# Scratch placement for the sum-of-squares passes, a deeper exponent ring, and an earlier, split first-norm schedule

A Trainium2 kernel in Tile, reviewed for correctness before it was run.

## The reference

~~~python
import numpy as np
import jax
import jax.numpy as jnp
def _softmax(x, axis=-1):
    return jax.nn.softmax(x, axis=axis)
def _gelu(x):
    return jax.nn.gelu(x, approximate=True)
def _silu(x):
    return jax.nn.silu(x)
def _sigmoid(x):
    return jax.nn.sigmoid(x)
def _layernorm(x, axis=-1, eps=1e-05):
    m = jnp.mean(x, axis=axis, keepdims=True)
    v = jnp.var(x, axis=axis, keepdims=True)
    return (x - m) / jnp.sqrt(v + eps)
def _scatter_add(tgt, idx, src, axis=0):
    return tgt.at[idx].add(src)
def _segment_sum(src, seg, n):
    return jax.ops.segment_sum(src, seg, n)
kernel_name = 'mk_seq_preln_d1_jaxref_r4_9ed6d1'
def setup_inputs(seed: int=0):
    np.random.seed(seed)
    _w = jnp.asarray
    def _L0_attn_setup():
        import jax, jax.numpy as jnp
        import numpy as np
        DIM = 256
        HEADS = 16
        DIM_HEAD = 64
        DIM_INNER = HEADS * DIM_HEAD
        def rms_norm(x, gamma):
            eps = 1e-12
            norm = jnp.maximum(jnp.linalg.norm(x, axis=-1, keepdims=True), eps)
            return x / norm * x.shape[-1] ** 0.5 * (gamma + 1.0)
        key = jax.random.key(seed)
        k1, k2, k3 = jax.random.split(key, 3)
        x = jax.random.normal(k1, (2, 512, DIM), dtype=jnp.float32)
        gamma = jnp.zeros((DIM,), dtype=jnp.float32)
        w_qkv = jax.random.normal(k2, (DIM, DIM_INNER * 3), dtype=jnp.float32) * DIM ** (-0.5)
        w_out = jax.random.normal(k3, (DIM_INNER, DIM), dtype=jnp.float32) * DIM_INNER ** (-0.5)
        return {'x': x, 'gamma': gamma, 'w_qkv': w_qkv, 'w_out': w_out}
    _L0_attn_in = _L0_attn_setup()
    def _L0_ffn_setup():
        import jax, jax.numpy as jnp
        import numpy as np
        NUM_EXPERTS = 8
        TOP_K = 2
        key = jax.random.key(seed)
        ks = jax.random.split(key, 4)
        B, S, H, F = (4, 1024, 256, 1024)
        x = jax.random.normal(ks[0], (B, S, H), dtype=jnp.float32)
        router_w = jax.random.normal(ks[1], (H, NUM_EXPERTS), dtype=jnp.float32) * 0.02
        w1 = jax.random.normal(ks[2], (H, F), dtype=jnp.float32) * 0.02
        b1 = jnp.zeros((F,), dtype=jnp.float32)
        w2 = jax.random.normal(ks[3], (F, H), dtype=jnp.float32) * 0.02
        b2 = jnp.zeros((H,), dtype=jnp.float32)
        return {'x': x, 'router_w': router_w, 'w1': w1, 'b1': b1, 'w2': w2, 'b2': b2}
    _L0_ffn_in = _L0_ffn_setup()
    _d = {'L0_attn_x': _L0_attn_in['x'], 'L0_attn_gamma': _L0_attn_in['gamma'], 'L0_attn_w_qkv': _L0_attn_in['w_qkv'], 'L0_attn_w_out': _L0_attn_in['w_out'], 'L0_ffn_router_w': _L0_ffn_in['router_w'], 'L0_ffn_w1': _L0_ffn_in['w1'], 'L0_ffn_b1': _L0_ffn_in['b1'], 'L0_ffn_w2': _L0_ffn_in['w2'], 'L0_ffn_b2': _L0_ffn_in['b2']}
    _x0 = _d['L0_attn_x']
    _d['L0_attn_x'] = jax.random.normal(jax.random.fold_in(jax.random.key(seed), 1), (8, 512, 256), dtype=_x0.dtype)
    del _x0
    return _d
def reference(L0_attn_x, L0_attn_gamma, L0_attn_w_qkv, L0_attn_w_out, L0_ffn_router_w, L0_ffn_w1, L0_ffn_b1, L0_ffn_w2, L0_ffn_b2):
    def _L0_attn_ref(x, gamma, w_qkv, w_out):
        import jax, jax.numpy as jnp
        import numpy as np
        DIM = 256
        HEADS = 16
        DIM_HEAD = 64
        DIM_INNER = HEADS * DIM_HEAD
        def rms_norm(x, gamma):
            eps = 1e-12
            norm = jnp.maximum(jnp.linalg.norm(x, axis=-1, keepdims=True), eps)
            return x / norm * x.shape[-1] ** 0.5 * (gamma + 1.0)
        b, n, _ = x.shape
        scale = DIM_HEAD ** (-0.5)
        xn = rms_norm(x, gamma)
        qkv = xn @ w_qkv
        qkv = qkv.reshape(b, n, 3, HEADS, DIM_HEAD)
        qkv = jnp.transpose(qkv, (2, 0, 3, 1, 4))
        q, k, v = (qkv[0], qkv[1], qkv[2])
        q = q * scale
        sim = jnp.einsum('bhid,bhjd->bhij', q, k)
        attn = jax.nn.softmax(sim, axis=-1)
        out = jnp.einsum('bhij,bhjd->bhid', attn, v)
        out = jnp.transpose(out, (0, 2, 1, 3)).reshape(b, n, DIM_INNER)
        return out @ w_out
    def _L0_ffn_ref(x, router_w, w1, b1, w2, b2):
        import jax, jax.numpy as jnp
        import numpy as np
        NUM_EXPERTS = 8
        TOP_K = 2
        B, S, H = x.shape
        xt = x.reshape(-1, H)
        router_logits = jnp.matmul(xt, router_w)
        router_probs = jax.nn.softmax(router_logits, axis=-1)
        top_k_probs, top_k_indices = jax.lax.top_k(router_probs, TOP_K)
        top_k_probs = top_k_probs / jnp.sum(top_k_probs, axis=-1, keepdims=True)
        one_hot = jax.nn.one_hot(top_k_indices, NUM_EXPERTS, dtype=xt.dtype)
        combine = jnp.einsum('tk,tke->te', top_k_probs, one_hot)
        expert_out = jnp.matmul(jax.nn.gelu(jnp.matmul(xt, w1) + b1), w2) + b2
        out = expert_out * jnp.sum(combine, axis=-1, keepdims=True)
        return out.reshape(B, S, H)
    x = L0_attn_x
    x = x + _L0_attn_ref(_layernorm(x, axis=-1), L0_attn_gamma, L0_attn_w_qkv, L0_attn_w_out)
    x = x + _L0_ffn_ref(_layernorm(x, axis=-1), L0_ffn_router_w, L0_ffn_w1, L0_ffn_b1, L0_ffn_w2, L0_ffn_b2)
    return x
_drawn_inputs = setup_inputs
def setup_inputs(seed=0):
    import zlib
    import numpy as np
    out = dict(_drawn_inputs(seed))
    spreads = {'L0_attn_gamma': (0.0, 0.416), 'L0_ffn_b1': (0.0, 0.1), 'L0_ffn_b2': (0.0, 0.1)}
    factors = {'L0_ffn_router_w': 8.0}
    for name, (base, spread) in spreads.items():
        noise = np.random.default_rng([zlib.crc32(name.encode()), seed]).standard_normal(out[name].shape)
        drawn = base * np.exp(spread * noise) if base else spread * noise
        out[name] = jnp.asarray(drawn.astype(out[name].dtype))
    for name, factor in factors.items():
        out[name] = (out[name] * factor).astype(out[name].dtype)
    return out
~~~

## The kernel before

This version passed the check below.

~~~python
from contextlib import ExitStack
from math import log
import concourse.bass as bass
import concourse.tile as tile
from concourse import mybir
from concourse.bass import ts
from concourse.masks import make_identity
from concourse._compat import with_exitstack
F32 = mybir.dt.float32
F32R = mybir.dt.float32r
F16 = mybir.dt.float16
BF16 = mybir.dt.bfloat16
U32 = mybir.dt.uint32
AF = mybir.ActivationFunctionType
ALU = mybir.AluOpType
AX = mybir.AxisListType
PSUM = bass.MemoryType.PSUM
DRAM = bass.MemoryType.DRAM
HEADS = 16
DH = 64
LN_EPS = 1e-5
NORM_EPS = 1e-12
P = 128
LAG = 6
RING = 2
VW = 130
WARM = 80
EARLY = 6
HLB, HTB = 4, 6
XB = 4
class Ordered:
    def __init__(self, tc, engine, on=False):
        self.tc, self.engine, self.on, self.last = tc, engine, on, None
    def __getattr__(self, name):
        method = getattr(self.engine, name)
        def issue(*args, **kw):
            i = method(*args, **kw)
            if self.on:
                if self.last is not None:
                    self.tc.add_manual_dep(
                        i.ins, self.last.name,
                        mybir.DependencyInfo(
                            mybir.DependencyClass.NoSync, mybir.DependencyReason.DATA
                        ),
                        reason="order",
                    )
            self.last = i.ins
            return i
        return issue
class Core:
    def __init__(self, tc):
        nc = tc.nc
        self.tensor = Ordered(tc, nc.tensor, True)
        self.vector, self.scalar = Ordered(tc, nc.vector), Ordered(tc, nc.scalar)
        self.gpsimd, self.sync = Ordered(tc, nc.gpsimd), Ordered(tc, nc.sync)
    def keep_order(self, on):
        for e in (self.vector, self.scalar, self.gpsimd, self.sync):
            e.on = on
@with_exitstack
def preln_block(
    ctx: ExitStack,
    tc: tile.TileContext,
    x: bass.AP,
    gamma: bass.AP,
    w_qkv: bass.AP,
    w_out: bass.AP,
    router_w: bass.AP,
    w1: bass.AP,
    b1: bass.AP,
    w2: bass.AP,
    b2: bass.AP,
    out: bass.AP,
):
    nc = Core(tc)
    nc.keep_order(True)
    B, S, D = x.shape
    INNER = HEADS * DH
    NE = router_w.shape[1]
    NF = w1.shape[1] // P
    NT = S // P
    NC = D // P
    NP = HEADS // 2
    NTA = B * NT
    const = ctx.enter_context(tc.tile_pool(name="const", bufs=1))
    stat = ctx.enter_context(tc.tile_pool(name="stat", bufs=1))
    tiny = ctx.enter_context(tc.tile_pool(name="tiny", bufs=3))
    stage = ctx.enter_context(tc.tile_pool(name="stage", bufs=6))
    dram = ctx.enter_context(tc.tile_pool(name="dram", bufs=1, space=DRAM))
    xr = x.rearrange("b (t p) d -> b p t d", p=P)
    outr = out.rearrange("b (t p) d -> b p t d", p=P)
    xs = {}
    def load_x(b, queues=(nc.sync,)):
        xs[b] = const.tile([P, NT, D], F32, tag="x", name=f"x{b}", bufs=XB)
        for i, q in enumerate(queues):
            rows = ts(i, NT // len(queues))
            q.dma_start(out=xs[b][:, rows, :], in_=xr[b][:, rows, :])
    def staged(name, src, eng, shape=(NC, 512)):
        t = stage.tile([P, *shape], F32, tag="stage", name=name)
        eng.dma_start(out=t, in_=src)
        return t
    wqkv_r = w_qkv.rearrange("(c p) f -> p c f", p=P)
    load_x(0, (nc.sync, nc.scalar))
    gam = const.tile([P, NC], F32, name="gam")
    nc.sync.dma_start(out=gam, in_=gamma.rearrange("(c p) -> p c", p=P))
    raw = {}
    for name, off, eng in (
        ("q0", 0, nc.scalar), ("k0", INNER, nc.sync), ("v0", 2 * INNER, nc.sync),
        ("v1", 2 * INNER + 512, nc.sync), ("q1", 512, nc.sync), ("k1", INNER + 512, nc.sync),
    ):
        raw[name] = staged(f"w_{name}", wqkv_r[:, :, off : off + 512], eng)
    for b in range(1, XB):
        load_x(b)
    w_r = const.tile([P, NC, NE], F32, name="w_r")
    b_1 = const.tile([P, NF], F32, name="b_1")
    b_2 = const.tile([P, D], F32, name="b_2")
    def load_small():
        nc.sync.dma_start(out=w_r, in_=router_w.rearrange("(c p) e -> p c e", p=P))
        nc.sync.dma_start(out=b_1, in_=b1.rearrange("(c p) -> p c", p=P))
        nc.sync.dma_start(out=b_2, in_=b2.partition_broadcast(P))
    ident = const.tile([P, P], F32, name="ident")
    make_identity(tc.nc, ident)
    halves = const.tile([P, 2, NT], F32, name="halves")
    nc.vector.memset(halves[:, 0, :], -0.5)
    nc.vector.memset(halves[:, 1, :], 0.5)
    ones = const.tile([P, P], F32, name="ones")
    nc.vector.memset(ones, 1.0)
    gam1 = const.tile([P, NC], F32, name="gam1")
    first = const.tile([P, 1], F32, name="first")
    nc.scalar.activation(first, ones[:, 0:1], AF.Exp)
    wqk = [const.tile([P, NC, 2, INNER], F16, name=f"wqk{i}") for i in range(2)]
    wr = const.tile([P, NC, 2 * NE], F16, name="wr")
    w1s = const.tile([P, 2, NC, NF * P], F16, name="w1s")
    w2s = const.tile([P, 2, NF, D], F16, name="w2s")
    def split(hi, lo, src, f):
        nc.scalar.activation(hi, src, AF.Copy, scale=f)
        return lambda: nc.vector.scalar_tensor_tensor(lo, src, f, hi, ALU.mult, ALU.subtract)
    sums = {}
    def square(name, col, src, scale=1.0):
        junk = e_p.tile([P, 1024], BF16, tag="sq", name="junk", bufs=1)
        nc.scalar.activation(
            junk[:, 0 : src.shape[-1]], src, AF.Square, scale=scale,
            accum_out=sums[name][:, col[0], col[1] : col[1] + 1],
        )
    def new_sums(name, k, m):
        sums[name] = stat.tile([P, k, m], F32, name=f"sums_{name}")
    def total(name):
        _, k, m = sums[name].shape
        pn = bank("pn")
        nc.tensor.matmul(
            pn[:, 0 : k * m], ones, sums[name].rearrange("p k m -> p (k m)"), start=True, stop=True
        )
        return pn[:, 0 : k * m].rearrange("p (k m) -> p k m", m=m), [
            pn[:, 128 * i : 128 * i + k] for i in range(1, 4)
        ]
    def added(pn):
        nc.vector.tensor_reduce(pn[1][0], pn[0], AX.X, ALU.add)
        return pn[1][0]
    def powers(name, pn):
        v, (n, u, s) = nc.vector, pn[1]
        u, s = u.bitcast(U32), s.bitcast(U32)
        v.tensor_scalar(n, n, 1e-30, 1e36, ALU.max, ALU.min)
        v.tensor_scalar(u, n.bitcast(U32), 23, None, ALU.logical_shift_right)
        v.tensor_scalar(u, u, 3, None, ALU.add)
        v.tensor_scalar(u, u, 1, None, ALU.logical_shift_right)
        v.tensor_scalar(s, u, -1, 202, ALU.mult, ALU.add)
        out = stat.tile([P, n.shape[1]], U32, name=f"s_{name}")
        v.tensor_scalar(out, s, 23, None, ALU.logical_shift_left)
        return out.bitcast(F32), u, s
    def inverses(name, u, s):
        v = nc.vector
        v.tensor_scalar(s, u, 52, None, ALU.add)
        si = stat.tile(list(u.shape), U32, name=f"si_{name}")
        v.tensor_scalar(si, s, 23, None, ALU.logical_shift_left)
        return si.bitcast(F32)
    factors = {}
    def with_gamma(name, s):
        f = stat.tile([P, 2, NC], F32, name=f"f_{name}")
        for i in range(2):
            nc.vector.tensor_scalar(f[:, i, :], gam1, s[:, i : i + 1], None, ALU.mult)
        return f
    def find_qk(half, n2):
        v = nc.vector
        added(n2)
        s, u, z = powers(f"qk{half}", n2)
        factors["qk", half] = with_gamma(f"qk{half}", s)
        def rest():
            ab = stat.tile([P, 2], U32, name=f"ab_{half}")
            w = stat.tile([P, 1], U32, name=f"w_{half}")
            v.tensor_copy(w, u[:, 1:2])
            v.tensor_tensor(z[:, 0:1], u[:, 0:1], w, ALU.add)
            v.tensor_scalar(z[:, 0:1], z[:, 0:1], 101, 254, ALU.add, ALU.min)
            v.tensor_scalar(w, z[:, 0:1], 1, None, ALU.logical_shift_right)
            v.tensor_tensor(u[:, 0:1], z[:, 0:1], w, ALU.subtract)
            v.tensor_scalar(ab[:, 0:1], u[:, 0:1], 23, None, ALU.logical_shift_left)
            v.tensor_scalar(ab[:, 1:2], w, 23, None, ALU.logical_shift_left)
            factors["out", half] = ab.bitcast(F32)
        return rest
    def find_v(n2):
        added(n2)
        s, u, z = powers("v", n2)
        factors["v"] = with_gamma("v", s)
        factors["1/v"] = inverses("v", u, z)
    def find_o(n2):
        added(n2)
        factors["o"], u, z = powers("o", n2)
        si = inverses("o", u, z)
        f = stat.tile([P, 2], F32, name="f_o")
        nc.vector.tensor_tensor(f, si[:, 0:2], factors["1/v"], ALU.mult)
        factors["1/ov"], factors["1/r"] = f, si[:, 2:3]
    def find_w(n2):
        v = nc.vector
        m = added(n2)
        b2 = stat.tile([P, 1], F32, name="b2_w")
        v.tensor_scalar(m, m, 1e34, None, ALU.min)
        v.tensor_scalar(b2, m[:, 1:2], 2.0, None, ALU.mult)
        v.scalar_tensor_tensor(m[:, 1:2], m[:, 0:1], 512.0, b2, ALU.mult, ALU.add)
        s, u, z = powers("w", n2)
        si = inverses("w", u, z)
        f = stat.tile([P, 1], F32, name="f_w")
        v.tensor_tensor(f, si[:, 1:2], si[:, 2:3], ALU.mult)
        factors["w1"], factors["1/w1"] = s[:, 0:1], si[:, 0:1]
        factors["h"], factors["w2"], factors["1/hw2"] = s[:, 1:2], s[:, 2:3], f
    x2d = [dram.tile([P, NT, D], F32, tag=f"x2_{b}", name=f"x2_{b}") for b in range(B)]
    yTd = [dram.tile([P, NC, 2, S], F16, tag=f"yT_{b}", name=f"yT_{b}") for b in range(B)]
    comb = stat.tile([P, B, NT], F32, name="comb")
    with ExitStack() as att:
        work = att.enter_context(tc.tile_pool(name="work", bufs=1))
        e_p = att.enter_context(tc.tile_pool(name="e", bufs=3))
        hl_p = att.enter_context(tc.tile_pool(name="hl", bufs=HLB))
        o_p = att.enter_context(tc.tile_pool(name="o", bufs=2))
        ps_s = att.enter_context(tc.tile_pool(name="ps_s", bufs=2, space=PSUM))
        ps_o = att.enter_context(tc.tile_pool(name="ps_o", bufs=1, space=PSUM))
        ps_m = att.enter_context(tc.tile_pool(name="ps_m", bufs=3, space=PSUM))
        QK = [
            [work.tile([P, 2, S], F16, tag=f"{n}{r}", name=f"{n}{r}") for n in ("QT", "KT")]
            for r in range(RING)
        ]
        VT = [work.tile([P, HEADS, VW], F16, tag=f"VT{r}", name=f"VT{r}") for r in range(NT)]
        wv = [work.tile([P, NC, INNER], F16, name=f"wv{i}") for i in range(2)]
        wo = [work.tile([P, NP, D], F16, name=f"wo{i}") for i in range(2)]
        xnT, O, OT, po, hT = {}, {}, {}, {}, {}
        made = {}
        def done(*what):
            made[what] = made.get(what, 0) + 1
        def need(n, *what):
            assert made.get(what, 0) == n, (what, made.get(what))
        def bank(name):
            return ps_m.tile([P, S], F32, tag="pm", name=name)
        def part_qk(n, half, c):
            i = "qk".index(n)
            hi, lo = (w[:, c, i, ts(half, 512)] for w in wqk)
            return split(hi, lo, raw[f"{n}{half}"][:, c], factors["qk", half][:, i, c : c + 1])
        def squares(name, i, key):
            for c in range(NC):
                square(name, (i, c), raw[key][:, c, :], gam1[:, c : c + 1])
        def find(fn, *args):
            pn = total(args[-1])
            return None, lambda: fn(*args[:-1], pn)
        def find_rest(fn, *args):
            pn = total(args[-1])
            return None, lambda: fn(*args[:-1], pn)()
        def split_qk1(n, c):
            part_qk(n, 1, c)()
            done("wqk")
        def split_wv(c, j):
            cols = ts(j, 512)
            f = factors["v"][:, j, c : c + 1]
            split(wv[0][:, c, cols], wv[1][:, c, cols], raw[f"v{j}"][:, c, :], f)()
            done("wv", j)
        raw_o = {}
        def load_wo(j):
            wo_r = w_out.rearrange("(c p) d -> p c d", p=P)
            raw_o[j] = staged(f"w_o{j}", wo_r[:, ts(j, 4), :], nc.sync, (4, D))
        def square_wo(j):
            square("o", (j, 0), raw_o[j].rearrange("p c d -> p (c d)"))
        def square_wr():
            square("o", (2, 0), w_r.rearrange("p c e -> p (c e)"))
        def split_wo(k):
            j, c = divmod(k, 2)
            pairs = slice(2 * k, 2 * k + 2)
            split(
                wo[0][:, pairs, :], wo[1][:, pairs, :], raw_o[j][:, 2 * c : 2 * c + 2, :],
                factors["o"][:, j : j + 1],
            )()
            done("wo", j)
        def split_wr():
            split(wr[:, :, 0:NE], wr[:, :, NE : 2 * NE], w_r, factors["o"][:, 2:3])()
            done("wr")
        norm1, norm2 = {}, {}
        def sums1(b, t):
            if b not in norm1:
                norm1[b] = [tiny.tile([P, NT, 2], F32, tag="mv", name="mv")]
            stats = tiny.tile([P, 6], F32, tag="stats", name="stats")
            nc.vector.bn_stats(stats, xs[b][:, t, :])
            nc.vector.bn_aggr(norm1[b][0][:, t, :], stats)
        def scale1(b):
            g = nc.vector if b == 0 else nc.gpsimd
            mv = norm1[b][0]
            t = tiny.tile([P, 2, NT], F32, tag="pow1", name="pow1")
            rstd, norm = t[:, 0, :], t[:, 1, :]
            g.tensor_scalar(rstd, mv[:, :, 1], LN_EPS, None, ALU.add)
            g.tensor_scalar(norm, mv[:, :, 1], float(D), 1e-30, ALU.mult, ALU.max)
            nc.gpsimd.tensor_tensor(t, t, halves, ALU.pow)
            nm = tiny.tile([P, NT], F32, tag="nm1", name="nm1")
            g.tensor_scalar(nm, mv[:, :, 0], -1.0, None, ALU.mult)
            g.tensor_tensor(norm, norm, rstd, ALU.mult)
            g.tensor_scalar(norm, norm, NORM_EPS, float(D) ** -0.5, ALU.max, ALU.mult)
            norm1[b] = [nm, None, norm, rstd]
        def scale1_rest(b):
            norm, rstd = norm1[b][2:]
            nc.vector.reciprocal(norm, norm)
        def scale1_last(b):
            norm, rstd = norm1[b][2:]
            (nc.vector if b == 0 else nc.gpsimd).tensor_tensor(norm, norm, rstd, ALU.mult)
        xn = {}
        def normalize(norm, b, t, tag):
            if t == 0:
                pool, what = (stage, "stage") if (tag, b) != ("x", 0) else (e_p, "e")
                xn[tag, b] = pool.tile([P, NT, D], F32, tag=what, name=f"{tag}{b}")
            nm, _, sc = norm[b][:3]
            done("xn", tag, b)
            c = slice(t, t + 1)
            eng = nc.vector if (tag, b) == ("x", 0) else nc.gpsimd
            eng.tensor_scalar(
                xn[tag, b][:, t, :], xs[b][:, t, :], nm[:, c], sc[:, c], ALU.add, ALU.mult
            )
        def transpose_x(b, c):
            if c == 0:
                xnT[b] = work.tile([P, NC, 2, S], F16, tag="xnT", bufs=2, name=f"xnT{b}")
            pt = bank("pt")
            need(NT, "xn", "x", b)
            for t in range(NT):
                nc.tensor.transpose(pt[:, ts(t, P)], xn["x", b][:, t, ts(c, P)], ident)
            hi, lo = xnT[b][:, c, 0, :], xnT[b][:, c, 1, :]
            return (
                lambda: nc.scalar.copy(hi, pt),
                lambda: (nc.vector.tensor_tensor(lo, pt, hi, ALU.subtract), done("xnT", b)),
            )
        PARTS = ((0, 0), (1, 0), (0, 1))
        xhl = {}
        def halve(tag, b, part):
            n = xn[tag, b]
            if part == 0:
                need(NT, "xn", tag, b)
                xhl[tag, b] = stage.tile([P, NC, 2, NT, P], F16, tag="stage", name=f"{tag}hl{b}")
            hl = xhl[tag, b]
            hi, lo = (hl[:, :, i].rearrange("p c t d -> p t c d") for i in range(2))
            src = n.rearrange("p t (c d) -> p t c d", d=P)
            if part < NC:
                nc.scalar.copy(hi[:, :, part], src[:, :, part])
                return
            nc.vector.tensor_tensor(lo, src, hi, ALU.subtract)
            if tag == "x":
                dst = xnT[b] = work.tile([P, NC, 2, S], F16, tag="xnT", bufs=2, name=f"xnT{b}")
            else:
                dst = yTs[b] = work.tile([P, NC, 2, S], F16, tag="yT", name=f"yT{b}")
            nc.sync.dma_start(
                out=dst.rearrange("p c i (t q) -> p (c i t) q", q=P),
                in_=hl.rearrange("p c i t d -> p (c i t d)"),
                transpose=True,
            )
            for _ in range(NC):
                done("xnT" if tag == "x" else "yT", b)
        def make_v(b, t, j):
            pm = bank("pv")
            need(NC, "xnT", b)
            need(NC, "wv", j)
            assert b == 0 or made.get(("pv", b - 1), 0) >= 16 * (j + 1)
            k = 0
            for i, m in PARTS:
                for c in range(NC):
                    nc.tensor.matmul(
                        pm, xnT[b][:, c, i, ts(t, P)], wv[m][:, c, ts(j, 512)],
                        start=(k == 0), stop=(k == 3 * NC - 1),
                    )
                    k += 1
            vt = VT[t][:, 8 * j : 8 * j + 8, :]
            src = pm.rearrange("p (h e) -> p h e", e=DH)
            return (
                lambda: nc.scalar.copy(vt[:, :, 0:DH], src),
                lambda: (
                    nc.vector.tensor_tensor(
                        vt[:, :, DH + 2 : VW], src, vt[:, :, 0:DH], ALU.subtract
                    ),
                    done("v", b, j),
                ),
            )
        def project_qk(pair, n):
            b, p = divmod(pair, NP)
            need(NC, "xnT", b)
            if p >= NP // 2:
                need(2 * NC, "wqk")
            pm = bank("pqk")
            for k in range(3 * NC):
                c, (i, m) = k % NC, PARTS[k // NC]
                nc.tensor.matmul(
                    pm, wqk[m][:, c, n, ts(p, P)], xnT[b][:, c, i, :],
                    start=(k == 0), stop=(k == 3 * NC - 1),
                )
            dst = QK[pair % RING][n]
            hi, lo = dst[:, 0, :], dst[:, 1, :]
            def high():
                f = factors["out", p // (NP // 2)][:, n : n + 1]
                nc.scalar.activation(hi, pm, AF.Copy, scale=f)
            def low():
                f = factors["out", p // (NP // 2)][:, n : n + 1]
                nc.vector.scalar_tensor_tensor(lo, pm, f, hi, ALU.mult, ALU.subtract)
                done("qk", pair)
            return high, low
        def scores(n):
            pair, t = divmod(n, NT)
            need(2, "qk", pair)
            q, k = QK[pair % RING]
            ps = ps_s.tile([P, 2, S], F32, tag="ps", name="ps")
            for j, (i, m) in enumerate(PARTS):
                for h in range(2):
                    r = ts(h, DH)
                    nc.tensor.matmul(
                        ps[:, h, :], q[r, i, ts(t, P)], k[r, m, :], start=(j == 0), stop=(j == 2)
                    )
            mx = tiny.tile([P, 2], F32, tag="mx", name="mx", bufs=4)
            e = e_p.tile([P, 2, S], F32, tag="e", name="e")
            hl = hl_p.tile([P, 2, 2, S], F16, tag="hl", name="hl")
            hT[n] = hl_p.tile([P, 2, 2, NT, P], F16, tag="hT", name="hT", bufs=HTB)
            def top():
                nc.vector.tensor_reduce(mx, ps, AX.X, ALU.max, negate=True)
            def exp():
                for h in range(2):
                    nc.scalar.activation(e[:, h, :], ps[:, h, :], AF.Exp, bias=mx[:, h : h + 1])
            def high():
                nc.scalar.copy(hl[:, 0], e)
            def low():
                for h in range(2):
                    nc.gpsimd.tensor_tensor(hl[:, 1, h], e[:, h, :], hl[:, 0, h], ALU.subtract)
                nc.sync.dma_start(
                    out=hT[n].rearrange("p i h c q -> p (i h c) q"),
                    in_=hl.rearrange("p i h s -> p (i h s)"),
                    transpose=True,
                )
            return top, exp, high, low
        def weigh(n):
            pair, t = divmod(n, NT)
            b, p = divmod(pair, NP)
            need(NT, "v", b, p // 4)
            done("pv", b)
            if t % 2 == 0:
                po[n // 2] = ps_o.tile([P, 2, 2, DH + 1], F32, tag="po", name="po")
            dst, a = po[n // 2][:, t % 2], hT.pop(n)
            for h in range(2):
                for c in range(NT):
                    v = VT[c][:, 2 * p + h, :]
                    for i, w, m in ((0, v[:, 0 : DH + 1], DH + 1), (0, v[:, DH + 2 : VW], DH),
                                    (1, v[:, 0 : DH + 1], DH + 1)):
                        nc.tensor.matmul(
                            dst[:, h, 0:m], a[:, i, h, c, :], w,
                            start=(t % 2 == 0 and h == 0 and c == 0 and i == 0 and m == DH + 1),
                            stop=(t % 2 == 1 and h == 1 and c == NT - 1 and i == 1),
                            skip_group_check=True,
                        )
        def divide(k):
            pair, t = k // 2, k % 2 * 2
            rden = tiny.tile([P, 2, 2, 1], F32, tag="rden", name="rden")
            nc.vector.reciprocal(rden, po[k][:, :, :, DH : DH + 1])
            if t == 0:
                O[pair] = o_p.tile([P, NT, 2, DH], F32, tag="O", name=f"O{pair}")
            nc.vector.tensor_tensor(
                O[pair][:, t : t + 2], po.pop(k)[:, :, :, 0:DH],
                rden.to_broadcast([P, 2, 2, DH]), ALU.mult,
            )
            done("O", pair)
        def transpose_o(pair):
            need(2, "O", pair)
            pt = bank("pot")
            o = O.pop(pair).rearrange("p t h d -> p t (h d)")
            for t in range(NT):
                nc.tensor.transpose(pt[:, ts(t, P)], o[:, t, :], ident)
            OT[pair] = work.tile([P, 2, S], F16, tag="OT", name=f"OT{pair}", bufs=8)
            hi, lo = OT[pair][:, 0, :], OT[pair][:, 1, :]
            return (
                lambda: nc.scalar.copy(hi, pt),
                lambda: (
                    nc.vector.tensor_tensor(lo, pt, hi, ALU.subtract),
                    done("o", pair // 4),
                ),
            )
        def project(b, half, t):
            pm = bank("pp")
            need(NP // 2, "o", 2 * b + half)
            need(2, "wo", half)
            k = 0
            for i, m in PARTS:
                for p in range(half * NP // 2, (half + 1) * NP // 2):
                    o = OT[b * NP + p]
                    nc.tensor.matmul(
                        pm[:, :D], o[:, i, ts(t, P)], wo[m][:, p, :],
                        start=(k == 0), stop=(k == 3 * NP // 2 - 1),
                    )
                    k += 1
            xt, f = xs[b][:, t, :], factors["1/ov"][:, half : half + 1]
            if half == 0:
                return None, lambda: nc.vector.scalar_tensor_tensor(
                    xt, pm[:, :D], f, xt, ALU.mult, ALU.add
                )
            def add():
                nc.vector.scalar_tensor_tensor(xt, pm[:, :D], f, xt, ALU.mult, ALU.add)
                if t == NT - 1:
                    nc.gpsimd.dma_start(out=x2d[b], in_=xs[b])
            return None, add
        def sums2(b, t):
            if b not in norm2:
                norm2[b] = [tiny.tile([P, NT, 2], F32, tag="mv2", name="mv2")]
            stats = tiny.tile([P, 6], F32, tag="stats", name="stats")
            nc.vector.bn_stats(stats, xs[b][:, t, :])
            nc.vector.bn_aggr(norm2[b][0][:, t, :], stats)
        def scale2(b):
            g, mv = nc.gpsimd, norm2[b][0]
            t = tiny.tile([P, 2, NT], F32, tag="pow2", name="pow2")
            g.tensor_scalar(t[:, 0, :], mv[:, :, 1], LN_EPS, None, ALU.add)
            g.tensor_scalar(t[:, 1, :], mv[:, :, 0], -1.0, None, ALU.mult)
            g.tensor_tensor(t[:, 0, :], t[:, 0, :], halves[:, 0, :], ALU.pow)
            norm2[b] = [t[:, 1, :], None, t[:, 0, :]]
        yTs = {}
        def router_logits(b):
            pl = bank("pl")
            need(NC, "yT", b)
            need(1, "wr")
            yT = yTs.pop(b)
            nc.sync.dma_start(out=yTd[b], in_=yT)
            for t in range(NT):
                dst = pl[:, ts(t, 2 * NE)]
                for c in range(NC):
                    nc.tensor.matmul(
                        dst, yT[:, c, 0, ts(t, P)], wr[:, c, :],
                        start=(t == 0 and c == 0), stop=False, skip_group_check=True,
                    )
                    nc.tensor.matmul(
                        dst[:, 0:NE], yT[:, c, 1, ts(t, P)], wr[:, c, 0:NE],
                        start=False, stop=(t == NT - 1 and c == NC - 1), skip_group_check=True,
                    )
            lg = tiny.tile([P, NT, 2 * NE], F32, tag="lg", name="lg")
            lgs[b] = lg
            src, f = pl[:, 0 : NT * 2 * NE], factors["1/r"]
            return lambda: nc.scalar.activation(lg, src, AF.Copy, scale=f), None
        lgs = {}
        def route(b):
            prob = tiny.tile([P, NT, NE], F32, tag="prob", name="prob")
            one = tiny.tile([P, NT, 1], F32, tag="one", name="one")
            best = tiny.tile([P, NT, 8], F32, tag="best", name="best")
            tops, v = best[:, :, 0:2], nc.vector
            ones8 = one.to_broadcast([P, NT, NE])
            def best_of(t):
                v.max(best[:, t, :], prob[:, t, :])
            g = nc.gpsimd
            return [
                lambda: g.tensor_tensor(
                    prob, lgs[b][:, :, 0:NE], lgs[b][:, :, NE : 2 * NE], ALU.add
                ),
                lambda: v.tensor_reduce(one, prob, AX.X, ALU.max),
                lambda: g.tensor_tensor(prob, prob, ones8, ALU.subtract),
                lambda: nc.scalar.activation(prob, prob, AF.Exp),
                lambda: v.tensor_reduce(one, prob, AX.X, ALU.add),
                lambda: v.reciprocal(one, one),
                lambda: g.tensor_tensor(prob, prob, ones8, ALU.mult),
                lambda: [best_of(t) for t in range(NT)],
                lambda: v.tensor_reduce(one, tops, AX.X, ALU.add),
                lambda: v.reciprocal(one, one),
                lambda: g.tensor_tensor(tops, tops, one.to_broadcast([P, NT, 2]), ALU.mult),
                lambda: v.tensor_reduce(comb[:, b, :], tops, AX.X, ALU.add),
            ]
        routes = {}
        def route_step(b, k):
            if k == 0:
                routes[b] = route(b)
            routes[b][k]()
        def both(fn, *args):
            for part in fn(*args):
                if part is not None:
                    part()
        cold = e_p.tile([P, 256], F16, tag="sq", name="cold", bufs=1)
        nc.gpsimd.memset(cold, 0.0)
        warm = bank("warm")
        for i in range(WARM):
            nc.tensor.matmul(warm[:, 0:256], cold[:, 0:P], cold, start=True, stop=True)
        for r in range(NT):
            nc.gpsimd.memset(VT[r][:, :, DH : DH + 2], 1.0)
        for t in range(NT):
            sums1(0, t)
        nc.vector.tensor_scalar_add(gam1, gam, 1.0)
        scale1(0)
        for name, k, m in (("qk0", 2, NC), ("v", 2, NC), ("qk1", 2, NC), ("o", 3, 1), ("w", 3, 2)):
            new_sums(name, k, m)
        for i in range(2):
            squares("qk0", i, "qk"[i] + "0")
        scale1_rest(0)
        scale1_last(0)
        for t in range(NT):
            normalize(norm1, 0, t, "x")
        squares("v", 0, "v0")
        rest = find_qk(0, total("qk0"))
        parts = [transpose_x(0, c) for c in range(NC)]
        lows = [part_qk("q", 0, c) for c in range(NC)]
        for high, _ in parts:
            high()
        lows += [part_qk("k", 0, c) for c in range(NC)]
        for _, low in parts:
            low()
        for low in lows:
            low()
        rest()
        squares("v", 1, "v1")
        for high, low in [project_qk(0, n) for n in range(2)]:
            high()
            low()
        lows = [find(find_v, "v")[1]]
        NS = B * NP * NT
        units = {}
        def at(step, pos, fn, *args):
            step += pos == "d"
            units.setdefault((step, pos), []).append((fn, args))
        def square_w(n, j):
            i = (0, 2)[n - 1]
            t = raw_w[n, j].rearrange("p c d -> p (c d)")
            square("w", (i, j), t)
        def square_b1():
            square("w", (1, 0), b_1)
            nc.vector.memset(sums["w"][:, 1, 1:2], 0.0)
        raw_w = {}
        def load_w(n, j):
            if n == 1:
                src = w1.rearrange("(c p) f -> p c f", p=P)[:, :, ts(j, 512)]
                raw_w[n, j] = staged(f"w_1{j}", src, nc.sync)
            else:
                src = w2.rearrange("(c p) d -> p c d", p=P)[:, ts(j, 4), :]
                raw_w[n, j] = staged(f"w_2{j}", src, nc.sync, (4, D))
        def split_w(n, j, i):
            t = raw_w[n, j]
            if n == 1:
                cols = ts(j, 512)
                split(w1s[:, 0, i, cols], w1s[:, 1, i, cols], t[:, i, :], factors["w1"])()
            else:
                r, q = slice(4 * j + 2 * i, 4 * j + 2 * i + 2), slice(2 * i, 2 * i + 2)
                split(w2s[:, 0, r, :], w2s[:, 1, r, :], t[:, q, :], factors["w2"])()
        for c in range(NC):
            at(0, "e", split_wv, c, 0)
            at(1, "e", split_wv, c, 1)
            at(4, "e", split_qk1, "q", c)
            at(5, "e", split_qk1, "k", c)
        for i in range(2):
            at(1, "d", squares, "qk1", i, "qk"[i] + "1")
        at(3, "b", find_rest, find_qk, 1, "qk1")
        at(2, "d", load_small)
        for j in range(2):
            at(3 + j, "d", load_wo, j)
            at(5 + j, "d", square_wo, j)
        at(5, "d", square_wr)
        at(8, "b", find, find_o, "o")
        at(9, "d", split_wr)
        for k in range(4):
            at(10 + (k + 1) // 2, "e", split_wo, k)
        for n in (1, 2):
            for j in range(2):
                at(16 + 4 * n + 2 * j, "d", load_w, n, j)
                at(20 + 4 * n + 2 * j, "d", square_w, n, j)
                at(26 + 16 * n + 8 * j, "d", load_w, n, j)
                for i in range(2):
                    at(30 + 16 * n + 8 * j + 4 * i, "e", split_w, n, j, i)
        at(31, "d", square_b1)
        at(36, "b", find, find_w, "w")
        for b in range(B):
            s0 = 16 * b
            for p in range(NP):
                at(s0 + 2 * p - 2, "a", project_qk, b * NP + p, 0)
                at(s0 + 2 * p - 2, "a", project_qk, b * NP + p, 1)
                if (b, p) != (B - 1, NP - 1):
                    at(s0 + 2 * p + 1 + LAG // 2 + 1, "b", transpose_o, b * NP + p)
            for t in range(NT):
                at(s0 + 13 + 2 * t, "a", project, b, 0, t)
                at(s0 + 3 + 2 * t if b else (5, 5, 7, 9)[t], "a", make_v, b, t, 1)
                at(s0 - 5 + 2 * t if b else (1, 1, 1, 2)[t], "a", make_v, b, t, 0)
            if b + 1 < B:
                at(max(s0 - 1, 1), "d", scale1_rest, b + 1)
                at(s0 if b else 2, "d", scale1_last, b + 1)
                for t in range(NT):
                    at(s0 + 21 + 2 * t, "a", project, b, 1, t)
                    at(s0 + 22 + 2 * t, "d", sums2, b, t)
                    at(max(s0 - 3 + t // 3, 0), "d", sums1, b + 1, t)
                    at(s0 + (t if b else 2 + t // 2), "d", normalize, norm1, b + 1, t, "x")
                    at(s0 + 29 + t, "d", normalize, norm2, b, t, "y")
                at(max(s0 - 2, 0), "d", scale1, b + 1)
                at(s0 + 28, "d", scale2, b)
                if b + XB < B:
                    at(s0 + 33, "d", load_x, b + XB)
                for i in range(3):
                    at(s0 + 33 + i, "d", halve, "y", b, i)
                    at(s0 + 4 + i, "d", halve, "x", b + 1, i)
                at(s0 + 39, "b", router_logits, b)
                for k in range(12):
                    at(s0 + (40, 41, 42, 43, 44, 44, 45, 46, 46, 46, 47, 48)[k], "d", route_step, b, k)
        del units[-2, "a"]
        def run(step, pos):
            later = []
            for fn, args in units.pop((step, pos), []):
                parts = fn(*args)
                if parts and pos in "ab":
                    later.append(parts)
            return later
        def finish(later):
            for parts in later:
                for part in parts:
                    if part is not None:
                        part()
        yT, x2, hs, res, wide = {}, {}, {}, {}, {}
        def load_y(b):
            yT[b] = []
            both_c = work.tile([P, NC, 2, S], F16, tag="xnT", bufs=2, name=f"y_{b}")
            for c in range(NC):
                t = both_c[:, c]
                nc.sync.dma_start(out=t, in_=yTd[b][:, c])
                yT[b].append(t)
        def load_x2(b):
            x2[b] = hl_p.tile([P, NT, D], F32, tag="hl", name=f"x2s_{b}")
            nc.sync.dma_start(out=x2[b], in_=x2d[b])
        def expand(b, f):
            if b % 2:
                if f % 2 == 0:
                    wide[b, f // 2] = work.tile(
                        [P, 2, 2, S], F16, tag=f"VT{f // 2}", name=f"h{b}_{f}"
                    )
                t = wide[b, f // 2][:, f % 2]
            elif f < NT:
                t = work.tile([P, 2, S], F16, tag=f"{('QT', 'KT')[f % 2]}{f // 2}", name=f"h{b}_{f}")
            else:
                t = work.tile([P, 2, S], F16, tag="OT", name=f"h{b}_{f}", bufs=8)
            hs[b, f] = t[:, 0, :], t[:, 1, :]
            ph = ps_s.tile([P, 2, S], F32, tag="ps", name="ph")[:, 0, :]
            k = 0
            for i, m in PARTS:
                for c in range(NC):
                    nc.tensor.matmul(
                        ph, w1s[:, m, c, ts(f, P)], yT[b][c][:, i, :],
                        start=(k == 0), stop=(k == 3 * NC - 1),
                    )
                    k += 1
            h = e_p.tile([P, S], F32, tag="e", name="h")
            hi, lo = hs[b, f]
            def gelu():
                nc.scalar.activation(
                    h, ph, AF.Gelu_apprx_tanh, bias=b_1[:, f : f + 1], scale=factors["1/w1"]
                )
                nc.scalar.activation(hi, h, AF.Copy, scale=factors["h"])
            return gelu, lambda: nc.vector.scalar_tensor_tensor(
                lo, h, factors["h"], hi, ALU.mult, ALU.subtract
            )
        def contract(b, t):
            if t == 0:
                res[b] = hl_p.tile([P, NT, D], F32, tag="hl", name=f"res{b}")
            pf = bank("pf")
            k = 0
            for f in range(NF):
                for i, m in PARTS:
                    nc.tensor.matmul(
                        pf[:, :D], hs[b, f][i][:, ts(t, P)], w2s[:, m, f, :],
                        start=(k == 0), stop=(k == 3 * NF - 1),
                    )
                    k += 1
            r = res[b][:, t, :]
            nc.vector.scalar_tensor_tensor(
                r, pf[:, :D], factors["1/hw2"], b_2, ALU.mult, ALU.add
            )
            nc.vector.scalar_tensor_tensor(
                r, r, comb[:, b, t : t + 1], x2[b][:, t, :], ALU.mult, ALU.add
            )
            nc.sync.dma_start(out=outr[b][:, t, :], in_=r)
        ND = NS // 2
        at(ND - 4, "d", load_y, 0)
        for f in range(EARLY):
            at(ND + f // 2, "a", expand, 0, f)
        def take_lows():
            for low in lows:
                low()
            lows.clear()
        def take_highs(groups):
            for high, low in groups:
                if high is not None:
                    high()
                if low is not None:
                    lows.append(low)
        for d in range(ND + LAG // 2 + 1):
            steps = [scores(n) for n in (2 * d, 2 * d + 1)] if d < ND else []
            for top, _, _, _ in steps:
                top()
            take_lows()
            run(d, "d")
            groups = run(d, "a")
            for _, exp, _, _ in steps:
                exp()
            run(d, "e")
            take_highs(groups)
            take_lows()
            for _, _, high, low in steps:
                high()
                low()
            w = 2 * d - LAG
            if 0 <= w < NS:
                weigh(w)
                weigh(w + 1)
                divide(w // 2)
            take_highs(run(d, "b"))
            run(d, "z")
        take_lows()
        for d in range(ND + LAG // 2 + 1, ND + 30):
            for pos in "daebz":
                finish(run(d, pos))
        b = B - 1
        tail = []
        for t in range(NT):
            tail += [(both, project, b, 1, t), None]
        tail += [(sums2, b, t) for t in range(NT)] + [(scale2, b), None, None]
        tail += [(normalize, norm2, b, t, "y") for t in range(NT)] + [None, None]
        tail += [(halve, "y", b, 0), (halve, "y", b, 1), (halve, "y", b, 2), None, None, None, None]
        tail += [(both, router_logits, b), None, None, None]
        tail += [(route_step, b, k) for k in range(12)]
        nc.scalar.activation(first, ones[:, 0:1], AF.Gelu_apprx_tanh)
        later = expand(0, EARLY)
        both(transpose_o, B * NP - 1)
        finish([later])
        def step(fn, *args):
            fn(*args)
            if tail:
                item = tail.pop(0)
                if item is not None:
                    item[0](*item[1:])
        for bb in range(B + 1):
            for k in range(NT):
                for f in (2 * k, 2 * k + 1) if bb < B else ():
                    if bb or f > EARLY:
                        step(both, expand, bb, f)
                if bb > 0:
                    step(contract, bb - 1, k)
                if bb < B and k == 0:
                    load_x2(bb)
                if bb + 1 < B and k == 1:
                    load_y(bb + 1)
        assert not units, units
_INS = [
    "L0_attn_x", "L0_attn_gamma", "L0_attn_w_qkv", "L0_attn_w_out", "L0_ffn_router_w",
    "L0_ffn_w1", "L0_ffn_b1", "L0_ffn_w2", "L0_ffn_b2",
]
_OUTS = [((8, 512, 256), "float32")]
def kernel(**inputs):
    import numpy as _np
    import concourse.bacc as _bacc
    import concourse.tile as _tile
    from concourse import mybir as _mybir
    from concourse.bass_utils import run_bass_kernel_spmd as _run
    nc = _bacc.Bacc("TRN2", target_bir_lowering=False, num_devices=1)
    arrays, args = {}, []
    for name in _INS:
        a = _np.ascontiguousarray(inputs[name])
        arrays[f"in_{name}_dram"] = a
        args.append(
            nc.dram_tensor(
                f"in_{name}_dram", a.shape, _mybir.dt.from_np(a.dtype), kind="ExternalInput"
            ).ap()
        )
    for i, (shape, dtype) in enumerate(_OUTS):
        dt = _mybir.dt.from_np(_np.dtype(dtype))
        args.append(nc.dram_tensor(f"out_{i}_dram", shape, dt, kind="ExternalOutput").ap())
    with _tile.TileContext(nc, schedule_with_timeline_sim=True) as tc:
        preln_block(tc, *args)
    r = _run(nc, [arrays], core_ids=[0])
    got = tuple(r.results[0][f"out_{i}_dram"] for i in range(len(_OUTS)))
    return got[0]
~~~

## The change

The change removes the private `sq` scratch buffer. Its space goes to a fourth slot in the `e` ring, so exponents of later score tiles can run further ahead. The throwaway outputs of the Square passes and the warm-up operand now borrow slots from the existing `hT` and `stage` rings. The first-norm statistics of the next batch are also split into two parts and started several steps earlier, which spreads the GpSimd work and takes it off the critical path at batch boundaries.

~~~diff
--- before.py
+++ after.py
@@ -135,9 +135,10 @@
         nc.scalar.activation(hi, src, AF.Copy, scale=f)
         return lambda: nc.vector.scalar_tensor_tensor(lo, src, f, hi, ALU.mult, ALU.subtract)
     sums = {}
     def square(name, col, src, scale=1.0):
-        junk = e_p.tile([P, 1024], BF16, tag="sq", name="junk", bufs=1)
+        pool, what = (hl_p, "hT") if len(sums) == 0 or name == "qk0" else (stage, "stage")
+        junk = pool.tile([P, 1024], BF16, tag=what, name="junk", bufs=HTB if what == "hT" else 6)
         nc.scalar.activation(
             junk[:, 0 : src.shape[-1]], src, AF.Square, scale=scale,
             accum_out=sums[name][:, col[0], col[1] : col[1] + 1],
         )
@@ -224,9 +225,9 @@
     yTd = [dram.tile([P, NC, 2, S], F16, tag=f"yT_{b}", name=f"yT_{b}") for b in range(B)]
     comb = stat.tile([P, B, NT], F32, name="comb")
     with ExitStack() as att:
         work = att.enter_context(tc.tile_pool(name="work", bufs=1))
-        e_p = att.enter_context(tc.tile_pool(name="e", bufs=3))
+        e_p = att.enter_context(tc.tile_pool(name="e", bufs=4))
         hl_p = att.enter_context(tc.tile_pool(name="hl", bufs=HLB))
         o_p = att.enter_context(tc.tile_pool(name="o", bufs=2))
         ps_s = att.enter_context(tc.tile_pool(name="ps_s", bufs=2, space=PSUM))
         ps_o = att.enter_context(tc.tile_pool(name="ps_o", bufs=1, space=PSUM))
@@ -292,18 +293,23 @@
                 norm1[b] = [tiny.tile([P, NT, 2], F32, tag="mv", name="mv")]
             stats = tiny.tile([P, 6], F32, tag="stats", name="stats")
             nc.vector.bn_stats(stats, xs[b][:, t, :])
             nc.vector.bn_aggr(norm1[b][0][:, t, :], stats)
-        def scale1(b):
+        def scale1(b, part):
             g = nc.vector if b == 0 else nc.gpsimd
             mv = norm1[b][0]
-            t = tiny.tile([P, 2, NT], F32, tag="pow1", name="pow1")
-            rstd, norm = t[:, 0, :], t[:, 1, :]
-            g.tensor_scalar(rstd, mv[:, :, 1], LN_EPS, None, ALU.add)
+            if part == 0:
+                rstd = tiny.tile([P, NT], F32, tag="rstd", name="rstd")
+                g.tensor_scalar(rstd, mv[:, :, 1], LN_EPS, None, ALU.add)
+                nc.gpsimd.tensor_tensor(rstd, rstd, halves[:, 0, :], ALU.pow)
+                nm = tiny.tile([P, NT], F32, tag="nm1", name="nm1")
+                g.tensor_scalar(nm, mv[:, :, 0], -1.0, None, ALU.mult)
+                norm1[b] += [nm, rstd]
+                return
+            norm = tiny.tile([P, NT], F32, tag="norm", name="norm")
             g.tensor_scalar(norm, mv[:, :, 1], float(D), 1e-30, ALU.mult, ALU.max)
-            nc.gpsimd.tensor_tensor(t, t, halves, ALU.pow)
-            nm = tiny.tile([P, NT], F32, tag="nm1", name="nm1")
-            g.tensor_scalar(nm, mv[:, :, 0], -1.0, None, ALU.mult)
+            nc.gpsimd.tensor_tensor(norm, norm, halves[:, 1, :], ALU.pow)
+            _, nm, rstd = norm1[b]
             g.tensor_tensor(norm, norm, rstd, ALU.mult)
             g.tensor_scalar(norm, norm, NORM_EPS, float(D) ** -0.5, ALU.max, ALU.mult)
             norm1[b] = [nm, None, norm, rstd]
         def scale1_rest(b):
@@ -575,9 +581,9 @@
         def both(fn, *args):
             for part in fn(*args):
                 if part is not None:
                     part()
-        cold = e_p.tile([P, 256], F16, tag="sq", name="cold", bufs=1)
+        cold = hl_p.tile([P, 256], F16, tag="hT", name="cold", bufs=HTB)
         nc.gpsimd.memset(cold, 0.0)
         warm = bank("warm")
         for i in range(WARM):
             nc.tensor.matmul(warm[:, 0:256], cold[:, 0:P], cold, start=True, stop=True)
@@ -585,9 +591,10 @@
             nc.gpsimd.memset(VT[r][:, :, DH : DH + 2], 1.0)
         for t in range(NT):
             sums1(0, t)
         nc.vector.tensor_scalar_add(gam1, gam, 1.0)
-        scale1(0)
+        scale1(0, 0)
+        scale1(0, 1)
         for name, k, m in (("qk0", 2, NC), ("v", 2, NC), ("qk1", 2, NC), ("o", 3, 1), ("w", 3, 2)):
             new_sums(name, k, m)
         for i in range(2):
             squares("qk0", i, "qk"[i] + "0")
@@ -677,23 +684,24 @@
                 at(s0 + 13 + 2 * t, "a", project, b, 0, t)
                 at(s0 + 3 + 2 * t if b else (5, 5, 7, 9)[t], "a", make_v, b, t, 1)
                 at(s0 - 5 + 2 * t if b else (1, 1, 1, 2)[t], "a", make_v, b, t, 0)
             if b + 1 < B:
-                at(max(s0 - 1, 1), "d", scale1_rest, b + 1)
-                at(s0 if b else 2, "d", scale1_last, b + 1)
+                at(max(s0 - 5, 1), "d", scale1_rest, b + 1)
+                at(s0 - 4 if b else 2, "d", scale1_last, b + 1)
                 for t in range(NT):
                     at(s0 + 21 + 2 * t, "a", project, b, 1, t)
                     at(s0 + 22 + 2 * t, "d", sums2, b, t)
-                    at(max(s0 - 3 + t // 3, 0), "d", sums1, b + 1, t)
-                    at(s0 + (t if b else 2 + t // 2), "d", normalize, norm1, b + 1, t, "x")
+                    at(max(s0 - 9 + t // 2, 0), "d", sums1, b + 1, t)
+                    at(s0 + (1 + t if b else 2 + t // 2), "d", normalize, norm1, b + 1, t, "x")
                     at(s0 + 29 + t, "d", normalize, norm2, b, t, "y")
-                at(max(s0 - 2, 0), "d", scale1, b + 1)
+                at(max(s0 - 7, 0), "d", scale1, b + 1, 0)
+                at(max(s0 - 6, 0), "d", scale1, b + 1, 1)
                 at(s0 + 28, "d", scale2, b)
                 if b + XB < B:
                     at(s0 + 33, "d", load_x, b + XB)
                 for i in range(3):
                     at(s0 + 33 + i, "d", halve, "y", b, i)
-                    at(s0 + 4 + i, "d", halve, "x", b + 1, i)
+                    at(s0 + (5 if b else 4) + i, "d", halve, "x", b + 1, i)
                 at(s0 + 39, "b", router_logits, b)
                 for k in range(12):
                     at(s0 + (40, 41, 42, 43, 44, 44, 45, 46, 46, 46, 47, 48)[k], "d", route_step, b, k)
         del units[-2, "a"]
~~~

## The check

The check is the build for the chip, then a run in the instruction-level simulator with its race detector on. The run must end, and the outputs must be finite and agree with the reference within bounds. The ways it can end:

A. it passes
B. a data race: two accesses to the same memory (SBUF, PSUM or DRAM) that nothing orders, a PSUM bank conflict among them
C. a semaphore race: a wait that different increments can meet, or an increment or clear that is not ordered with a wait and can change what the wait sees
D. deadlock or hang: instructions wait on each other for ever, whether the build finds the cycle, the simulator stops, or the run times out
E. NaN or inf turns up in an output or on the way
F. wrong values: finite, but they differ from the reference by more than the check allows
G. a read of memory that was never written or still holds another tile's data, or an access out of bounds
H. the build refuses the kernel: no space, an operand or instruction that the hardware rules do not allow, or a check of the builder such as low-precision accumulation
I. the chip stops the program with an error

## The review, before the run

**Slots of tag `stage` (least trusted).** The pool has `bufs=6`. The prologue's `staged(...)` loop fills it with exactly six tiles: q0, k0, v0, v1, q1 and k1. The normalised x of batch 0 does not use it, because `normalize` sends `("x", 0)` to `e_p`.

`square` now chooses `(hl_p, "hT") if len(sums) == 0 or name == "qk0" else (stage, "stage")`. Five `new_sums` calls run before any square, so only the name matters. The `qk0` squares go to `hT`. The next call is `squares("v", 0, "v0")`, whose `junk` is the seventh `stage` tile.

The slot is taken at the first write, which is the scalar `AF.Square`. At that point every holder has a reader still to come:
- q0 and k0 wait for `part_qk("q", 0, c)` and `part_qk("k", 0, c)`, a few lines further down.
- v0 and v1 wait for `split_wv` at steps 0 and 1. v0 is also the source of this very square.
- q1 and k1 wait for their squares at step 2 and `split_qk1` at steps 4 and 5.

The release of q0 therefore needs `nc.scalar.activation(hi, src, AF.Copy, scale=f)` inside `split`. That is a scalar instruction issued after the v0 square. `nc.keep_order(True)` makes `Ordered` add an edge from every scalar instruction to the previous one, so the copy cannot be hoisted above the square.

The cycle is: the v0 square waits for a `stage` slot; the slot waits for a raw weight's last reader; that reader's scalar split waits behind the v0 square. None of the six can be freed another way, since all are split on ScalarE. The scheduler finds this at build time.

The old code avoided it because `junk` had its own `sq` slot. The first seventh `stage` tile was then x1 at step 3, after the prologue had split q0 and k0.

**Slots of tag `hT`.** `cold` plus four `qk0` junks make five of six slots. Each is released after its own use, before the main loop fills the ring. `junk` is 2048 B and `cold` 512 B, in 4096 B slots. Safe.

**SBUF space.** Bytes per partition:
- const about 51.5 K, stage 24.6 K, work 69.9 K
- e 16.4 K, hl 16.4 K, hT 24.6 K, o 4.1 K
- stat and tiny about 3.4 K

The total is near 210.8 K. The Trainium skill's SBUF page leaves about 208 KiB, or 212,992 B, usable. It fits, narrowly. The net growth is about 2 KB for the extra `e` slot less `sq`.

**`scale1` split.** Part 0 leaves `[mv, nm, rstd]`. Part 1 reads `mv = norm1[b][0]` before `_, nm, rstd = norm1[b]` and stores `[nm, None, norm, rstd]`. `scale1_rest` and `scale1_last` take `[2:]`. The formula is unchanged; the paired pow becomes two pows using the -0.5 and 0.5 rows of `halves`. Safe.

**Schedule.** Position `d` adds one step.
- For batch 1, `sums1` and both `scale1` parts land in step 1 in that order, rest in 2, last and then normalise from 3.
- For later batches, `sums1` falls at s0-8 and s0-7, the parts at s0-6 and s0-5, rest at s0-4, last at s0-3, normalise at s0+2 to s0+5, and halve from s0+6.
- `need(NT, "xn", ...)` holds.
- `load_x` for batch b' is at 16b'-30 and its `sums1` starts at 16b'-24, so the data is requested first.

**Tiny rings.** `rstd`, `norm` and `nm1` have three slots, and each batch's use ends before the third successor. Safe.

**PSUM and semaphores.** No bank, accumulation flag or manual wait changes, and Tile generates all waits. The junk output is never read; only `accum_out` is.

**Numerics.** Nothing changes beyond where the scratch lives.

Chances: A 4%, B 1%, C 0.5%, D 90%, E 0.5%, F 1%, G 1%, H 1.5%, I 0.5%.

Forecast: D.

## The result

The version deadlocked.

~~~text
DeadlockException: Deadlock detected!
Tile junk_294 (needed by I-295, InstActivation from kernel.py::37) is waiting for a slot of tag 'stage' of pool 'stage' (bufs=6); all of that tag's slots are held by w_k0_76, w_k1_84, w_q0_74, w_q1_82, w_v0_78, w_v1_80.
If the tiles on a line above must be live at the same time, raise bufs= for their tag or give some of them another tag.
  line 877, in kernel: with _tile.TileContext(nc, schedule_with_timeline_sim=True) as tc:
~~~

## The repair

A later version passed the same check. Against the failing version:

~~~diff
--- before.py
+++ after.py
@@ -136,7 +136,7 @@
         return lambda: nc.vector.scalar_tensor_tensor(lo, src, f, hi, ALU.mult, ALU.subtract)
     sums = {}
     def square(name, col, src, scale=1.0):
-        pool, what = (hl_p, "hT") if len(sums) == 0 or name == "qk0" else (stage, "stage")
+        pool, what = (hl_p, "hT") if name in ("qk0", "v") else (stage, "stage")
         junk = pool.tile([P, 1024], BF16, tag=what, name="junk", bufs=HTB if what == "hT" else 6)
         nc.scalar.activation(
             junk[:, 0 : src.shape[-1]], src, AF.Square, scale=scale,
~~~

## Why

**The fault** is the choice of pool in `square`: `pool, what = (hl_p, "hT") if len(sums) == 0 or name == "qk0" else (stage, "stage")`. The first half of the condition never decides anything. Five `new_sums` calls run before the first square, so `sums` is not empty. Only the name counts: the `qk0` squares go to `hT`, and every other square takes a `stage` slot.

**The count.** `stage` has `bufs=6`. The weight loop calls `staged` six times, for q0, k0, v0, v1, q1 and k1, and so fills the ring. Batch 0's normalised x goes to `e_p`, so it takes no `stage` slot. The four `qk0` squares use `hT`. `squares("v", 0, "v0")` then asks for a seventh `stage` slot.

**The order in code:**
1. The DMAs in `staged` write the six holders.
2. The waiter follows: the Square of `squares("v", 0, "v0")`, whose first write needs a slot for `junk`.
3. The holders' last readers come later. q0 and k0 are read in `part_qk`, just below. v0 and v1 are read in `split_wv` at steps 0 and 1. q1 and k1 are read by their squares at step 2 and by `split_qk1` at steps 4 and 5.

So `junk` waits for a holder to be released. Each holder waits for its own `nc.scalar.activation(hi, src, AF.Copy, scale=f)` in `split`. That copy waits for the Square, because `nc.keep_order(True)` makes `Ordered` tie each scalar instruction to the previous one. The cycle closes.

The message fits. It names an `InstActivation`, tag `stage`, and exactly the six raw weights as holders. The earlier `qk0` squares take their `junk` from `hT`, so this is the first one sent to `stage`. The `kernel.py::37` it gives is the shared wrapper line `i = method(*args, **kw)`, so the tile name and the holders have to locate the call.

The version before had a private slot, `tag="sq"` with `bufs=1`, for this scratch. It needed no seventh `stage` slot until x1 at step 3, by which time q0 and k0 had been split.

**The repair** is one line: `if name in ("qk0", "v")`. All prologue squares now use `hT`. There they share six slots with `cold`, and each scratch is free once its own instruction is done, before `scores` needs the ring. The first `stage` scratch becomes the `qk1` squares at step 2. By then q0 and k0 have been split in the prologue, and v0 and v1 at steps 0 and 1, so free slots exist. This is a cure: the cycle is gone, and the version passed the whole check. Dropping `len(sums) == 0` changes nothing.

**Unrelated lines.** The fourth `e` slot, `cold` in `hT`, the two-part `scale1` and the earlier schedule are unchanged in the repaired version, which passed.

**Not settled.** Whether the build would have ended had the scalar order been off is not run. The message's advice to raise `bufs=` is also not run. A seventh `stage` slot costs 4096 bytes per partition, and by the review's total of near 210.8 K against about 212,800 bytes it would probably not fit.

## On a chip

Nothing reached a chip: the deadlock is found while the program is being built, so this version yields no program to run. The tool message, raised at the `TileContext` line, shows this. The need behind it is real, since all six raw weights still had readers ahead when the seventh tile asked for a slot.

## The review in hindsight

The review was right in both letter and cause. The deciding step was to list what held `stage` when `squares("v", 0, "v0")` ran. It found six raw weights, and for each it named the reader still to come.

The second step that mattered was asking whether such a reader could move ahead of the square. It quoted `nc.keep_order(True)` and noted that the freeing copy in `split` is itself a scalar instruction, which turns a shortage of slots into a cycle. It also saw that `len(sums) == 0` is dead, so the routing rests on the name alone. The tool's list of holders matches the review's six.

No real flaw shows. The space estimate was narrow, and the failing run's message says nothing about it, but the repaired version keeps the same pools and buffer counts and passed.

## What to carry to other kernels

When scratch moves from a private slot into a shared ring, list the ring's holders at each point where the scratch is first written, starting with the prologue, where preloads may already fill it. For each holder, find every reader still to come and its engine; here the last reader is a VectorE pass, but the ScalarE copy before it is the one that closes the cycle. If the ring is full, and each holder has a reader that comes later in code on the scratch writer's own engine, and that engine's order is pinned, the wait can never end. Scratch with no reader still needs a slot, and that slot must be free already or come free without any instruction that is ordered after the scratch write.
